# A change to a kernel

A Trainium2 kernel in Tile. Each change is traced through the code before it is run; then its result is given, and at the end why.

## The inputs

The reference program's inputs, by name, type and shape:

~~~text
x: float32 [1250, 512]
src: int32 [40000]
dst: int32 [40000]
L0_gnn_W_self: float32 [512, 512]
L0_gnn_W_neigh: float32 [512, 512]
L0_gnn_b: float32 [512]
L0_ffn_Wr_sp: float32 [512, 8]
L0_ffn_br_sp: float32 [8]
L0_ffn_Wr_fq: float32 [512, 8]
L0_ffn_br_fq: float32 [8]
L0_ffn_Ws1: float32 [512, 256]
L0_ffn_bs1: float32 [256]
L0_ffn_Ws2: float32 [256, 512]
L0_ffn_bs2: float32 [512]
L0_ffn_W1_sp: float32 [8, 512, 256]
L0_ffn_b1_sp: float32 [8, 256]
L0_ffn_W2_sp: float32 [8, 256, 512]
L0_ffn_b2_sp: float32 [8, 512]
L0_ffn_W1_fq: float32 [8, 512, 256]
L0_ffn_b1_fq: float32 [8, 256]
L0_ffn_W2_fq: float32 [8, 256, 512]
L0_ffn_b2_fq: float32 [8, 512]
L1_gnn_Wk: float32 [512, 256]
L1_gnn_bk: float32 [256]
L1_gnn_Wq: float32 [512, 256]
L1_gnn_bq: float32 [256]
L1_gnn_Wv: float32 [512, 256]
L1_gnn_bv: float32 [256]
L1_gnn_Wa: float32 [256, 512]
L1_gnn_ba: float32 [512]
L1_gnn_Wf: float32 [512, 512]
L1_gnn_bf: float32 [512]
L1_ffn_W_gate: float32 [512, 8]
L1_ffn_b_gate: float32 [8]
L1_ffn_W_thr: float32 [512, 1]
L1_ffn_b_thr: float32 [1]
L1_ffn_W_exp: float32 [8, 512, 512]
L1_ffn_b_exp: float32 [8, 512]
~~~

## The kernel

This version passes the check below. Parts that the changes do not touch are left out, as marked.

~~~python
from contextlib import ExitStack
import concourse.bass as bass
import concourse.tile as tile
from concourse import mybir
from concourse.bass import ds
from concourse.masks import make_identity
from concourse._compat import with_exitstack
FP = mybir.dt.float32
FR = mybir.dt.float32r
HP = mybir.dt.float16
I32 = mybir.dt.int32
U16 = mybir.dt.uint16
AF = mybir.ActivationFunctionType
OP = mybir.AluOpType
# ... lines 15 to 18 left out
N = 1250
D = 512
E = 8
H = 8
DK = 32
NE = 40000
TP = 125
NT = N // TP
KD = D // 128
S = 2 * NT
OV = 2 * E
NB = OV + 16 + 2 * E
# ... lines 31 to 38 stand in the diff
EC = NE // TP
CW = 14
W = 44
NC = N + W
BEHIND = 1
NSTEP = 2 * KD + NT * (2 * KD + 1)
MAGIC = 1.5 * 2.0 ** 23
@with_exitstack
def kernel_body(ctx: ExitStack, tc: tile.TileContext, a: dict, out: bass.AP):
    nc = tc.nc
    PS = bass.MemoryType.PSUM
    const = ctx.enter_context(tc.tile_pool(name="const", bufs=1))
    persist = ctx.enter_context(tc.tile_pool(name="persist", bufs=1))
    dram = ctx.enter_context(tc.tile_pool(name="dram", bufs=1, space=bass.MemoryType.DRAM))
    stage = ctx.enter_context(tc.tile_pool(name="stage", bufs=2))
    small = ctx.enter_context(tc.tile_pool(name="small", bufs=3))
    xnp = ctx.enter_context(tc.tile_pool(name="xnp", bufs=2))
    def tok(i):
        return slice(i * TP, (i + 1) * TP)
    def wide(i):
        return slice(i * TP, i * TP + 128)
    def split(hi, lo, src, engine=nc.vector):
        nc.scalar.copy(hi, src)
        engine.tensor_tensor(lo, src, hi.bitcast(FP), OP.subtract)
    def fill(s, *parts):
        at, shapes = 0, []
        for m in parts:
# ... lines 66 to 68 left out
            shapes.append((at, k, c))
            at += k * c
        return s, shapes
    def fetch(stage, *parts):
        return fill(stage.tile([128, KD * D], FP, name="ws", tag="ws"), *parts)
    def halves(fetched, pool, which=None, first=0, by_pool=False):
        s, shapes = fetched
        r = []
        for q, (at, k, c) in enumerate(shapes):
            if which in (None, q):
                hi, lo = (pool.tile([128, k, c], FR, name=f"{n}{first + q}", tag=f"{n}{first + q}") for n in ("wh", "wl"))
                split(hi, lo, s[:, at:at + k * c].rearrange("p (k c) -> p k c", k=k), nc.gpsimd if by_pool else nc.vector)
                r.append((hi, lo))
        return r
    def mm3(ps, lhs, rhs, start=True, stop=True):
        n = len(lhs)
        for q, ((lh, ll), (rh, rl)) in enumerate(zip(lhs, rhs)):
            nc.tensor.matmul(ps, lh, rh, start=start and q == 0, stop=False)
            nc.tensor.matmul(ps, lh, rl, start=False, stop=False)
            nc.tensor.matmul(ps, ll, rh, start=False, stop=stop and q == n - 1)
# ... lines 89 to 95 left out
    kept = const.tile([TP, NT, 2], FP, name="kept")
    Ysd = dram.tile([NB * 128, D], FP, name="Ysd")
# ... lines 98 to 111 left out
    slot_i = const.tile([TP, S], I32, name="slot_i")
    gate = const.tile([TP, S], FP, name="gate")
# ... lines 114 to 118 left out
    def stats(i, keep=None):
        st = small.tile([TP, 6], FP, name="st")
        nc.vector.bn_stats(st, x[:, i, :])
        mv = small.tile([TP, 2], FP, name="mv")
        nc.vector.bn_aggr(mv, st)
        both = small.tile([TP, 2], FP, name="both") if keep is None else keep[:, i, :]
        rstd, shift = both[:, 0:1], both[:, 1:2]
        nc.scalar.activation(rstd, mv[:, 1:2], AF.Sqrt, bias=eps)
        nc.vector.reciprocal(rstd, rstd)
        nc.vector.scalar_tensor_tensor(shift, mv[:, 0:1], -1.0, rstd, op0=OP.mult, op1=OP.mult)
        return rstd, shift
    def normed(i, scales, by_vector=False, pool=None):
        xn = (pool or xnp).tile([TP, D], FP, name="xn")
        if by_vector:
            nc.vector.tensor_scalar(xn, x[:, i, :], scales[0], scales[1], op0=OP.mult, op1=OP.add)
            return xn
        nc.scalar.activation(xn, x[:, i, :], AF.Identity, bias=scales[1], scale=scales[0])
        return xn
    def transposed(hi, lo, src, psum):
        pt = psum.tile([128, KD, TP], FP, name="pt", tag="sm")
        for k in range(KD):
            nc.tensor.transpose(pt[:, k, :], src[:, k * 128:(k + 1) * 128], ident[:TP, :TP])
        split(hi, lo, pt)
# ... lines 142 to 156 left out
    def spread(i, rows, xt, psum):
        xn = normed(i, stats(i))
# ... lines 159 to 171 left out
    def routed(i, xt, psum):
# ... lines 173 to 176 left out
        q = slice(2 * i, 2 * i + 2)
        w = [TP, 2, E]
        nc.vector.tensor_tensor(lgt[:, q], p[:TP, :2 * E].rearrange("p (s e) -> p s e", s=2), br, OP.add)
        nc.vector.tensor_reduce(gate[:, q], lgt[:, q], AX.X, OP.max)
        nc.vector.tensor_tensor(dif[:, q], lgt[:, q], gate[:, q, None].to_broadcast(w), OP.subtract)
        nc.vector.tensor_scalar(lgt[:, q], dif[:, q], 0.0, -float(E), op0=OP.is_equal, op1=OP.mult)
        nc.vector.tensor_tensor(lgt[:, q], lgt[:, q], e_i[:, None, :].to_broadcast(w), OP.add)
        nc.vector.tensor_reduce(gate[:, q], lgt[:, q], AX.X, OP.min)
        nc.vector.tensor_tensor(O[:, i].rearrange("p (s e) -> p s e", s=2), lgt[:, q],
                                gate[:, q, None].to_broadcast(w), OP.is_equal)
        yield
    def sm(psum, name):
        return psum.tile([128, BANK], FP, name=name, tag="sm")
    regs = const.tile([1, NG * GC + 1], I32, name="regs")
    gctx = ExitStack()
    gp = gctx.enter_context(tc.tile_pool(name="gp", bufs=1))
    rot = gctx.enter_context(tc.tile_pool(name="rot", bufs=2))
    pre_ctx = ExitStack()
    pre = pre_ctx.enter_context(tc.tile_pool(name="pre", bufs=1))
    ids_i = pre.tile([NG, 2, GE], I32, name="ids_i")
    nc.sync.dma_start(ids_i[:, 1, :], a["dst"].rearrange("(g e) -> g e", e=GE))
    nc.scalar.dma_start(ids_i[:, 0, :], a["src"].rearrange("(g e) -> g e", e=GE))
    ci = pre.tile([TP, NT * CW], I32, name="ci")
    nc.gpsimd.iota(ci, pattern=[[1, NT * CW]], base=0, channel_multiplier=0)
    cj = gp.tile([TP, NT * CW, GC], HP, name="cj")
    nc.vector.tensor_copy(cj, ci[:, :, None].to_broadcast([TP, NT * CW, GC]))
    C = gp.tile([126, NT, NC], FR, name="C")
    Js = [gp.tile([TP, NT, W, GC], HP, name=f"J{q}") for q in range(4)]
    for J in Js:
        nc.scalar.mul(J.rearrange("p a b c -> p (a b c)"), eps.to_broadcast([TP, NT * W * GC]), 0.0)
    for i in range(NT):
        (nc.scalar if i % 2 else nc.sync).dma_start(x[:, i, :], a["x"][tok(i), :])
    fetched = [fetch(stage, a[n]) for n in ("W_neighT", "W_selfT")]
# ... lines 210 to 216 stand in the diff
        fl = pre.tile([NG, GC + 2], FP, name="fl")
        nc.vector.tensor_copy(fl[:, :1], dst4[:, 0, 0:1])
        nc.vector.tensor_scalar(fl[:, 1:GC], dst4[:, 1:, 0], fl[:, 0:1], None, op0=OP.subtract)
        nc.vector.tensor_reduce(fl[:, GC:GC + 1], ids_i[:, 1, :], AX.X, OP.max)
        dl = pre.tile([NG, GE], FP, name="dl")
        dl4 = dl.rearrange("g (c e) -> g c e", e=TP)
        nc.vector.tensor_tensor(dl4, dst4, dst4[:, :, 0:1].to_broadcast([NG, GC, TP]), OP.subtract)
        ext = pre.tile([NG, 4], FP, name="ext")
        nc.vector.tensor_reduce(ext[:, 0:1], dl, AX.X, OP.max)
# ... lines 226 to 233 left out
        pf = pss.tile([1, GC + 2, NG], FP, name="pf", tag="sm")
        for q in range(GC + 2):
            nc.tensor.transpose(pf[:, q, :], fl[:, q:q + 1], ident[:NG, :NG])
        frow = pre.tile([1, GC + 2, NG], FP, name="frow")
        nc.vector.tensor_copy(frow, pf)
# ... lines 239 to 248 left out
        hi = pre.tile([NG, GE], FP, name="hi")
        nc.vector.tensor_scalar(hi, ids_i[:, 0, :], 1.0 / TP, -0.496, op0=OP.mult, op1=OP.add)
        nc.vector.tensor_scalar(hi, hi, MAGIC, MAGIC, op0=OP.add, op1=OP.subtract)
        lo = pre.tile([NG, GE], FP, name="lo")
        nc.vector.scalar_tensor_tensor(lo, hi, -float(TP), ids_i[:, 0, :], op0=OP.mult, op1=OP.add)
        nc.vector.scalar_tensor_tensor(dl, hi, float(CW), dl, op0=OP.mult, op1=OP.add)
# ... lines 255 to 261 left out
        wp = ph.enter_context(tc.tile_pool(name="wp", bufs=2))
# ... lines 263 to 265 left out
        def prepared(i):
            xn = normed(i, stats(i))
# ... lines 268 to 273 left out
        def steps():
            ws = []
            for f in fetched:
                hi, lo = (wp.tile([128, KD, D], FR, name=n, tag=n) for n in ("wh", "wl"))
                for k in range(KD):
                    part = f[0][:, k * D:(k + 1) * D]
# ... lines 280 to 315 left out
        with tc.If(bad_v == 0) as cond:
            with ExitStack() as arm:
                with tc.tile_pool(name="oh", bufs=4) as oh, \
                        tc.tile_pool(name="psc", bufs=4, space=PS) as psc:
                    work = steps()
                    why = dict(min_val=0, skip_runtime_bounds_check_because="checked before the branch")
                    def load_regs(at, n, engines, most):
                        _, v = nc.values_load_multi_w_load_instructions(
# ... lines 324 to 333 left out
                    for g in range(NG):
                        if g % 16 == 15 and g // 16 < 4:
                            clear(g // 16)
                        if g % 4 == 0:
                            base = load_regs(g // 2, 2, [PE, ACT], N - 1)
                            based = load_regs(NG // 2 + g // 2, 2, [DVE], N - 1)
# ... lines 340 to 342 left out
                        nc.vector.tensor_tensor(
                            J[:, :, :CW, :], cj.rearrange("p (i d) c -> p i d c", d=CW),
                            cells[:, 0, g, None, None, :].to_broadcast(shape), OP.is_equal)
                        L = oh.tile([TP, TP, GC], HP, name="L")
                        nc.vector.tensor_tensor(
                            L, cj[:, :TP], cells[:, 1, g, None, :].to_broadcast([TP, TP, GC]), OP.is_equal)
                        pc = psc.tile([TP, NT, W], FP, name="pc")
# ... lines 350 to 354 left out
                        todo.append((g, pc, (base, based)[g % 2][g % 4 // 2]))
                        if len(todo) > BEHIND:
                            merge(*todo.pop(0))
                        for _ in range((g + 1) * NSTEP // NG - g * NSTEP // NG):
                            next(work, None)
                    for t in todo:
                        merge(*t)
                    for _ in work:
                        pass
                fill(fetched[1][0], a["L0_ffn_Ws1"], a["L0_ffn_Ws2"])
# ... lines 365 to 372 stand in the diff
                            ni = min(4, NT - i0)
                            pt = psct.tile([128, 4, 126], FR, name="ptc")
                            for i in range(ni):
                                nc.tensor.transpose(pt[:, i, :], C[:, i0 + i, wide(j)], identr[:126, :126])
                            nc.scalar.activation(
                                ct[:, i0 * TP:(i0 + ni) * TP].rearrange("p (i q) -> p i q", q=TP),
                                pt[:TP, :ni, :TP].bitcast(FP), AF.Copy, accum_out=degs[:, b:b + 1])
                        nc.sync.dma_start(CTd[j], ct)
                        deg = small.tile([TP, 1], FP, name="deg")
                        nc.vector.tensor_reduce(deg, degs, AX.X, OP.add)
                        pa = sm(pss, "pa")
                        for i in range(NT):
                            for q, xw in enumerate((XWh, XWl)):
                                nc.tensor.matmul(pa, C[:TP, i, wide(j)], xw[:, i, :],
                                                 start=(i + q == 0), stop=(i + q == NT))
                            if i == NT // 2 and len(todo) > 1:
                                next(todo.pop(0), None)
                        for t in todo:
                            next(t)
                        todo.append(finish(j, pa[:TP], deg))
                        if j < NT - 1:
                            next(todo[-1])
        with cond.Else():
            with ExitStack() as arm:
                cp = arm.enter_context(tc.tile_pool(name="scp", bufs=1))
                psc = arm.enter_context(tc.tile_pool(name="spsc", bufs=1, space=PS))
                for _ in steps():
# ... lines 400 to 405 left out
                for q, n in enumerate(("src", "dst")):
                    nc.sync.dma_start(ids2[:, q, :], a[n].rearrange("(p c) -> p c", p=TP))
                nc.vector.tensor_copy(ids, ids2)
                cols_i = ints[:, 2 * EC:2 * EC + N + 6]
                nc.gpsimd.iota(cols_i, pattern=[[1, N + 6]], base=0, channel_multiplier=0)
                nc.vector.tensor_copy(cols[:, :N + 6], cols_i)
                oh = arm.enter_context(tc.tile_pool(name="soh", bufs=2))
                for q in range(4):
                    clear(q)
                for j in range(NT):
                    pc = psc.tile([TP, 3, BANK], FP, name="spc")
                    for c in range(EC):
                        od = oh.tile([TP, TP], HP, name="od")
                        nc.vector.tensor_scalar(od, cols[:, tok(j)], ids[:, 1, c:c + 1], None, op0=OP.is_equal)
                        os_ = flats[c % 2][:, :N]
                        nc.vector.tensor_scalar(os_, cols[:, :N], ids[:, 0, c:c + 1], None, op0=OP.is_equal)
                        for b in range(3):
                            w = min(BANK, N - b * BANK)
# ... lines 424 to 432 stand in the diff
                    pa = sm(pss, "spa")
                    for i in range(NT):
                        pt = sm(pss, "sptc")
                        both = xnp.tile([TP, D], FP, name="both", tag="xn")
                        cf, ci_ = both[:, :TP], both[:, 128:128 + TP]
                        nc.vector.tensor_copy(cf, ct[:, tok(i)])
                        nc.tensor.transpose(pt[:TP, :TP], cf, ident[:TP, :TP])
                        nc.vector.tensor_copy(ci_, pt[:TP, :TP])
                        for q, xw in enumerate((XWh, XWl)):
                            nc.tensor.matmul(pa[:TP], ci_, xw[:, i, :].bitcast(FP),
                                             start=(i + q == 0), stop=(i + q == NT))
                    parts = finish(j, pa[:TP], deg)
                    if j < NT - 1:
                        next(parts)
                        next(parts)
                    if j < NT - 2:
                        next(parts)
                fill(fetched[1][0], a["L0_ffn_Ws1"], a["L0_ffn_Ws2"])
    def stacked_rows(pool, rows, name):
        n = sum(r.shape[0] for r in rows)
        s = xnp.tile([n, D], FP, name="stk", tag="xn")
# ... lines 454 to 457 left out
        t = pool.tile([96, D], FR, name=name)
        nc.vector.memset(t.bitcast(FP), 0.0)
        for q in (0, 64):
            nc.scalar.copy(t[q:q + n], s)
        nc.vector.tensor_tensor(t[32:32 + n], s, t[:n].bitcast(FP), OP.subtract)
        return t
    def stacked_gates(pool, G, n, psum, name):
        t = pool.tile([96, NP], FR, name=name)
        nc.gpsimd.memset(t.bitcast(FP), 0.0)
        for i0 in range(0, NT, 4):
            ni = min(4, NT - i0)
            pt = psum.tile([128, BANK], FP, name="ptg", tag="sm")
            for i in range(ni):
                nc.tensor.transpose(pt[:n, tok(i)], G[:, i0 + i, :], ident[:TP, :TP])
            src, c = pt[:n, :ni * TP], slice(i0 * TP, (i0 + ni) * TP)
            for q in range(2):
                nc.scalar.copy(t[32 * q:32 * q + n, c], src)
# ... lines 475 to 483 stand in the diff
        b1 = bp.tile([128, 2 * E + 1, 2], FP, name="b1")
        nc.sync.dma_start(b1, a["b1_rows"].rearrange("e p m -> p e m"))
        list_i = bp.tile([128, NB], I32, name="list_i")
        regs2 = bp.tile([1, 9], I32, name="regs2")
        hsh, hsl = (bp.tile([128, 2, NU * 256], FR, name=n) for n in ("hsh", "hsl"))
        def rows_of(cols):
            xg = ep.tile([128, 2, D], FR, name="xg", tag="xg", bufs=4)
            for q in range(2):
                nc.gpsimd.indirect_dma_start(xg[:, q, :].bitcast(FP), None, xnd[:, :],
                                             bass.IndirectOffsetOnAxis(ap=cols[:, q:q + 1], axis=0))
            return xg
        def turned(xg):
            xs = [ep.tile([128, KD, 256], FR, name=f"xs{q}", tag=f"xs{q}") for q in range(2)]
            for b in range(2):
                pt = pss.tile([128, KD, 128], FR, name="ptx", tag="sm")
                for k in range(KD):
                    nc.tensor.transpose(pt[:, k, :], xg[:, b, k * 128:(k + 1) * 128], identr)
                split(*(t[:, :, b * 128:(b + 1) * 128] for t in xs), pt.bitcast(FP))
            return xs
        def first_product(xs, w1, bias, h=None, lo=nc.vector):
            hh, hl = h or (ep.tile([128, 2, 256], FR, name=n, tag=n) for n in ("hh", "hl"))
            for m in range(2):
                p = sm(pss, "ph")
                f = slice(m * 128, (m + 1) * 128)
                mm3(p[:, :256], [(w1[0][:, k, f], w1[1][:, k, f]) for k in range(KD)],
                    [(xs[0][:, k, :], xs[1][:, k, :]) for k in range(KD)])
                g = ep.tile([128, 256], FP, name="g", tag="g")
                nc.scalar.activation(g, p[:, :256], AF.Gelu, bias=bias[:, m:m + 1])
                nc.vector.tensor_copy(hh[:, m, :], g)
                lo.tensor_tensor(hl[:, m, :], g, hh[:, m, :].bitcast(FP), OP.subtract)
            return hh, hl
        def second_product(h, w2, dst):
            y = ep.tile([128, 2, D], FP, name="y", tag="y")
# ... lines 517 to 529 left out
        def shared_in(u):
            us = slice(u * 256, (u + 1) * 256)
            xs = turned(units.pop(0))
            return lambda: first_product(xs, ws1, b1[:, 0, :], (hsh[:, :, us], hsl[:, :, us]), nc.gpsimd if u < 2 else nc.vector)
        def shared_out(i):
            p = sm(pss, "psh")
            nc.tensor.matmul(p, Gs[:, wide(i)], b2s, start=True, stop=False)
            mm3(p, [(hsh[:, m, wide(i)], hsl[:, m, wide(i)]) for m in range(2)],
                [(ws2[0][:, m, :], ws2[1][:, m, :]) for m in range(2)], start=False)
            nc.vector.tensor_tensor(x[:, i, :], x[:, i, :], p[:TP], OP.add)
# ... lines 540 to 542 left out
        fr = ph.enter_context(ExitStack())
        fp = fr.enter_context(tc.tile_pool(name="fp", bufs=1))
# ... lines 545 to 578 left out
        with tc.high_priority():
            O8 = O[:, :NT].rearrange("p i (s e) -> p (i s) e", s=2)
            pr = pss.tile([TP, NT + 1, 2 * E], FP, name="prk", tag="sm")
# ... lines 582 to 608 left out
            first = fp.tile([TP, 2, S], FP, name="first")
# ... lines 610 to 630 left out
        with tc.high_priority(2000):
# ... lines 632 to 638 left out
            num = fp.tile([1, 9], FP, name="num")
# ... lines 640 to 658 left out
        def of_any(ex, st):
            bias = ep.tile([128, 2], FP, name="bias", tag="bias")
# ... lines 661 to 673 left out
        def bring(z):
            return weights(z) + (rows_of(list_i[:, block(z):block(z) + 2]),)
        def gather(i):
            yg = ep.tile([TP, D], FP, name="yg", tag="yg", bufs=3)
# ... lines 678 to 681 left out
        got = [bring(z) for z in range(3)]
        def first(z):
            xs = turned(got[z][2])
            w1, = halves(got[z][0], ep, 0, by_pool=z == 0)
            return lambda: first_product(xs, w1, got[z][1])
        nxt = first(0)
        n_ov = nc.values_load(regs2[0:1, 0:1], max_val=8, **why)
        with tc.For_i(1, n_ov, 1) as k:
            ex = nc.values_load(regs2[0:1, ds(k + 1, 1)], engines=SPe, max_val=2 * E - 1, **why)
            f, bias = of_any(ex, stage)
            cur = ep.tile([128, 2], I32, name="cur", tag="cur")
            nc.vector.tensor_copy(cur, list_i[:, ds(k * 2 + OV, 2)])
            v1, v2 = halves(f, ep)
            second_product(first_product(turned(rows_of(cur)), v1, bias), v2, Ysd[ds((k * 2 + OV) * 128, 256), :])
        ws2, = halves(f_sh, bp, 1, by_pool=True)
        h = nxt()
        nxt = first(1)
        n = len(order)
        done = 0
        for z in range(n):
            if z + 3 < n:
                got.append(bring(z + 3))
            w2, = halves(got[z][0], ep, 1)
            if z + 1 < n:
                h1 = nxt()
            if z + 2 < n:
                nxt = first(z + 2)
            second_product(h, w2, Ysd[block(z) * 128:(block(z) + 2) * 128, :])
            h = h1
            if z == 2:
                Gs, b2s = biases()
            if z > E + 1 and done < NT:
                for i in range(done, min(NT, done + 2)):
                    gather(i)
# ... lines 716 to 904 stand in the diff
        pss = ph.enter_context(tc.tile_pool(name="lps", bufs=8, space=PS))
        fetched = [fetch(stage, a["L1_ffn_W_exp"][e]) for e in range(2)]
        E1 = E + 1
        wg_s = lp.tile([128, KD, E1], FP, name="wg_s")
        nc.sync.dma_start(wg_s[:, :, :E], a["L1_ffn_W_gate"].rearrange("(k p) e -> p k e", p=128))
        nc.sync.dma_start(wg_s[:, :, E:], a["L1_ffn_W_thr"].rearrange("(k p) e -> p k e", p=128))
        wg = [lp.tile([128, (KD - 1) * E1 + 128], FR, name=f"wg{q}") for q in range(2)]
        for t in wg:
            nc.gpsimd.memset(t[:, KD * E1:].bitcast(FP), 0.0)
        split(wg[0][:, :KD * E1], wg[1][:, :KD * E1], wg_s.rearrange("p k e -> p (k e)"))
        bg = lp.tile([TP, E1], FP, name="bg")
        nc.sync.dma_start(bg[:, :E], a["L1_ffn_b_gate"][None, :].to_broadcast([TP, E]))
        nc.sync.dma_start(bg[:, E:], a["L1_ffn_b_thr"][None, :].to_broadcast([TP, 1]))
        bexp = stacked_rows(lp, [a["L1_ffn_b_exp"]], "bexp")
        xTh, xTl = (lp.tile([128, KD, NP], FR, name=n) for n in ("gxTh", "gxTl"))
        for t in (xTh, xTl):
            nc.gpsimd.memset(t[:, :, N:].bitcast(FP), 0.0)
# ... lines 922 to 930 stand in the diff
            transposed(xTh[:, :, tok(i)], xTl[:, :, tok(i)], xn, pss)
# ... lines 932 to 938 stand in the diff
        W1 = lp.tile([TP, NT, E1], FP, name="W1")
        nc.vector.tensor_tensor(W1, pl, bg[:, None].to_broadcast([TP, NT, E1]), OP.add)
        mx = lp.tile([TP, NT], FP, name="gmx")
        wide8 = [TP, NT, E]
        nc.vector.tensor_reduce(mx, W1[:, :, :E], AX.X, OP.max)
        nc.vector.tensor_tensor(W1[:, :, :E], W1[:, :, :E], mx[:, :, None].to_broadcast(wide8), OP.subtract)
        nc.vector.tensor_scalar(W1[:, :, E:], W1[:, :, E:], -1.0, None, op0=OP.mult)
        nc.scalar.activation(W1, W1, AF.Exp)
        den = lp.tile([TP, NT], FP, name="gden")
        nc.vector.tensor_reduce(den, W1[:, :, :E], AX.X, OP.add)
        nc.vector.reciprocal(den, den)
        thr = lp.tile([TP, NT], FP, name="thr")
        nc.vector.tensor_scalar(thr[:, :, None], W1[:, :, E:], 1.0, None, op0=OP.add)
        nc.vector.reciprocal(thr, thr)
        nc.vector.tensor_scalar(thr, thr, 0.25, None, op0=OP.mult)
        G = lp.tile([TP, NT, E], FP, name="gG")
        nc.vector.tensor_tensor(G, W1[:, :, :E], den[:, :, None].to_broadcast(wide8), OP.mult)
        nc.vector.tensor_tensor(G, G, thr[:, :, None].to_broadcast(wide8), OP.subtract)
        nc.vector.tensor_scalar(G, G, 0.0, None, op0=OP.max)
        nc.vector.tensor_reduce(den, G, AX.X, OP.add)
        nc.vector.scalar_tensor_tensor(den, den, 0.0, den, op0=OP.is_equal, op1=OP.add)
        nc.vector.reciprocal(den, den)
        nc.vector.tensor_tensor(G, G, den[:, :, None].to_broadcast(wide8), OP.mult)
        def expert(e, w, i):
            p = sm(pss, "pe")
            mm3(p, [(xTh[:, k, wide(i)], xTl[:, k, wide(i)]) for k in range(KD)],
                [(w[0][:, k, :], w[1][:, k, :]) for k in range(KD)])
            nc.vector.scalar_tensor_tensor(x[:, i, :], p[:TP], G[:, i, e:e + 1], x[:, i, :], op0=OP.mult, op1=OP.add)
        for e in range(E):
            if e + 1 < E:
                if e > 0:
                    fetched.append(fetch(stage, a["L1_ffn_W_exp"][e + 1]))
            for i in range(NT):
                expert(e, w, i)
                if i == 2 and e + 1 < E:
                    nxt = halves(fetched[e + 1], wp)[0]
# ... lines 975 to 1014 left out
~~~

## The check

Each version is built for the chip and then run in the instruction-level simulator with its race detector on. The run must end, and the outputs must be finite and agree with the reference within bounds. A version can fail by a data race, a semaphore race, a deadlock, NaN or inf, wrong values, a read of memory that it has not written, or a refusal by the build. The simulator fills memory that was never written with NaN and refuses most reads of bytes that still belong to an earlier tile. Tile gives a tile its slot at its first write; tiles of one tag take their slots in the order in which the code first writes them, while other ready work may be reordered; a deadlock over slots is found when the kernel is built.

## Change 1, to the kernel above

~~~diff
--- before.py
+++ after.py
@@ -31,8 +31,7 @@
 EPS = 1e-5
 BANK = 512
 NU = 5
-NP = 1254
-SP = 418
+NP = 1256
 GE = 500
 NG = NE // GE
 GC = GE // TP
@@ -210,7 +209,7 @@
     b_gnn0 = gp.tile([TP, D], FP, name="b_gnn0")
     nc.gpsimd.dma_start(b_gnn0, a["L0_gnn_b"][None, :].to_broadcast([TP, D]))
     nc.gpsimd.memset(C.bitcast(FP), 0.0)
-    CTd = dram.tile([NT, TP, NP], U16, name="CTd")
+    CTd = dram.tile([NT, TP, N], U16, name="CTd")
     with gctx as ph:
         pss = ph.enter_context(tc.tile_pool(name="pss", bufs=4, space=PS))
         dst4 = ids_i[:, 1, :].rearrange("g (c e) -> g c e", e=TP)
@@ -365,8 +364,7 @@
                 with tc.tile_pool(name="ctp", bufs=2) as ctp, tc.tile_pool(name="psct", bufs=4, space=PS) as psct:
                     todo = []
                     for j in range(NT):
-                        ct = ctp.tile([TP, NP], U16, name="ct")
-                        nc.vector.memset(ct[:, N:], 0)
+                        ct = ctp.tile([TP, N], U16, name="ct")
                         degs = small.tile([TP, 3], FP, name="degs")
                         nc.vector.memset(degs, 0.0)
                         for b, i0 in enumerate(range(0, NT, 4)):
@@ -424,9 +422,8 @@
                             nc.tensor.matmul(pc[:, b, :w], od, os_[:, b * BANK:b * BANK + w],
                                              start=(c == 0), stop=(c == EC - 1))
                     flat = pc.rearrange("p b c -> p (b c)")[:, :N]
-                    ct = cp.tile([TP, NP], U16, name="sct")
-                    nc.vector.memset(ct[:, N:], 0)
-                    nc.vector.tensor_copy(ct[:, :N], flat)
+                    ct = cp.tile([TP, N], U16, name="sct")
+                    nc.vector.tensor_copy(ct, flat)
                     nc.sync.dma_start(CTd[j], ct)
                     deg = small.tile([TP, 1], FP, name="sdeg")
                     nc.vector.tensor_reduce(deg, ct, AX.X, OP.add)
@@ -475,9 +472,10 @@
             nc.vector.tensor_tensor(t[64:64 + n, c], src, t[:n, c].bitcast(FP), OP.subtract)
         return t
     MID = 4
+    bctx, psctx = ExitStack(), ExitStack()
+    bp = bctx.enter_context(tc.tile_pool(name="bp", bufs=1))
+    pss = psctx.enter_context(tc.tile_pool(name="bps", bufs=8, space=PS))
     with ExitStack() as ph:
-        bp = ph.enter_context(tc.tile_pool(name="bp", bufs=1))
-        pss = ph.enter_context(tc.tile_pool(name="bps", bufs=8, space=PS))
         stage2 = ph.enter_context(tc.tile_pool(name="bstage", bufs=2))
         stages = [stage2, stage2, stage, stage]
         ep = ph.enter_context(tc.tile_pool(name="ep", bufs=2))
@@ -716,189 +714,236 @@
                 done += 2
             if z % 3 == 2 and z > 2 and z // 3 <= MID:
                 shared_out(z // 3 - 1)
-        for i in range(MID, NT):
-            shared_out(i)
-    THIRDS = [(0, 500, 4), (500, 376, 3), (875, 376, 3)]
+        held = list(range(MID, NT))
+    THIRDS = [(0, 500, 4), (500, 500, 4), (1000, 250, 2)]
+    COLS = [500, 500, 256]
     Qd = dram.tile([2, H * DK, NP], FP, name="Qd")
     Kd = dram.tile([2, H * DK, NP], FP, name="Kd")
-    with ExitStack() as ph:
-        ap = ph.enter_context(tc.tile_pool(name="ap", bufs=1))
-        KS = ap.tile([96, H, NP], FR, name="KS")
-        V = ap.tile([TP, NT, H // 2, 3, DK], FP, name="V")
-        nc.gpsimd.memset(V[:, :, :, 1, :], 1.0)
-        with ExitStack() as fr:
-            fp = fr.enter_context(tc.tile_pool(name="dfp", bufs=1))
-            f2 = fr.enter_context(tc.tile_pool(name="df2", bufs=3))
-            pss = fr.enter_context(tc.tile_pool(name="dps", bufs=8, space=PS))
-            f_qk = fetch(stage, a["L1_gnn_Wq"], a["L1_gnn_Wk"])
-            f_v = fetch(stage, a["L1_gnn_Wv"])
-            bqk = fp.tile([128, 2, 2], FP, name="bqk")
-            nc.sync.dma_start(bqk[:, 0, :], a["bq_cols"])
-            nc.sync.dma_start(bqk[:, 1, :], a["bk_cols"])
-            bv = fp.tile([TP, H * DK], FP, name="bv")
-            nc.sync.dma_start(bv, a["L1_gnn_bv"][None, :].to_broadcast([TP, H * DK]))
-            xTh, xTl = (fp.tile([128, KD, NP], FR, name=n) for n in ("dxTh", "dxTl"))
-            for t in (xTh, xTl):
-                nc.gpsimd.memset(t[:, :, N:].bitcast(FP), 0.0)
-            def queries_keys(c0):
-                c = slice(c0, c0 + SP)
-                xs = [(xTh[:, k, c], xTl[:, k, c]) for k in range(KD)]
-                for q, dst in ((1, Kd), (0, Qd)):
-                    for m in range(2):
-                        f = slice(m * 128, (m + 1) * 128)
-                        p = sm(pss, "pqk")
-                        mm3(p[:, :SP], [(wqk[q][0][:, k, f], wqk[q][1][:, k, f]) for k in range(KD)], xs)
-                        hi, lo = (f2.tile([128, SP], FR, name=n) for n in ("qh", "ql"))
-                        b = bqk[:, q, m:m + 1]
-                        nc.scalar.activation(hi, p[:, :SP], AF.Identity, bias=b)
-                        nc.vector.scalar_tensor_tensor(lo, p[:, :SP], b, hi.bitcast(FP), op0=OP.add, op1=OP.subtract)
-                        for z, t in enumerate((hi, lo)):
-                            nc.sync.dma_start(dst[z, f, c], t.bitcast(FP))
-                    if q == 1:
-                        for z, h in enumerate((0, 1, 0)):
-                            nc.sync.dma_start(KS[z * DK:(z + 1) * DK, :, c].bitcast(FP),
-                                              Kd[h, :, c].rearrange("(h p) c -> p h c", p=DK))
-            def values(i):
-                p = sm(pss, "pv")
-                mm3(p[:, :H * DK], [(xTh[:, k, wide(i)], xTl[:, k, wide(i)]) for k in range(KD)],
-                    [(wv[0][:, k, :], wv[1][:, k, :]) for k in range(KD)])
-                pairs = dict(q=2, d=DK)
-                nc.vector.tensor_tensor(V[:, i, :, 0::2, :], p[:TP, :H * DK].rearrange("p (h q d) -> p h q d", **pairs),
-                                        bv.rearrange("p (h q d) -> p h q d", **pairs), OP.add)
-            done = 0
-            for i in range(NT):
-                yg = f2.tile([TP, D], FP, name="yg")
-                c = 2 * i + 1
-                nc.gpsimd.indirect_dma_start(yg, None, Ysd[:, :],
-                                             bass.IndirectOffsetOnAxis(ap=slot_i[:, c:c + 1], axis=0))
-                nc.vector.scalar_tensor_tensor(x[:, i, :], yg, gate[:, c:c + 1], x[:, i, :], op0=OP.mult, op1=OP.add)
-                xn = normed(i, stats(i), pool=f2)
-                transposed(xTh[:, :, tok(i)], xTl[:, :, tok(i)], xn, pss)
-                nc.gpsimd.tensor_tensor(x[:, i, :], x[:, i, :], xn, OP.add)
-                if i == 0:
-                    wqk = halves(f_qk, fp)
-                    wv, = halves(f_v, fp, first=2)
-                if i in (3, 6, 9):
-                    queries_keys((i // 3 - 1) * SP)
-                    for t in range(done, i if i < NT - 1 else NT):
-                        values(t)
-                    done = i
-        ep = ph.enter_context(tc.tile_pool(name="dep", bufs=2))
-        e1 = ph.enter_context(tc.tile_pool(name="de1", bufs=1))
-        psc = ph.enter_context(tc.tile_pool(name="dpsc", bufs=3, space=PS))
-        pso = ph.enter_context(tc.tile_pool(name="dpso", bufs=2, space=PS))
-        ba = e1.tile([128, KD], FP, name="ba")
-        nc.sync.dma_start(ba, a["ba_cols"])
-        bf = e1.tile([TP, D], FP, name="bf")
-        nc.sync.dma_start(bf, a["L1_gnn_bf"][None, :].to_broadcast([TP, D]))
-        def queries(t, pr):
+    dend = dram.tile([2, 2, 2, 2000], FP, name="dend")
+    vctx, actx = ExitStack(), ExitStack()
+    vp = vctx.enter_context(tc.tile_pool(name="vp", bufs=1, side="right"))
+    V = vp.tile([TP, NT, H // 2, 3, DK], FP, name="V")
+    nc.gpsimd.memset(V[:, :, :, 1, :], 1.0)
+    with ExitStack() as fr:
+        f2 = fr.enter_context(tc.tile_pool(name="df2", bufs=3, side="right"))
+        fp = fr.enter_context(tc.tile_pool(name="dfp", bufs=1, side="right"))
+        f_v = fetch(stage, a["L1_gnn_Wv"])
+        f_qk = fetch(stage, a["L1_gnn_Wq"], a["L1_gnn_Wk"])
+        bqk = fp.tile([128, 2, 2], FP, name="bqk")
+        nc.sync.dma_start(bqk[:, 0, :], a["bq_cols"])
+        nc.sync.dma_start(bqk[:, 1, :], a["bk_cols"])
+        bv = fp.tile([TP, H * DK], FP, name="bv")
+        nc.sync.dma_start(bv, a["L1_gnn_bv"][None, :].to_broadcast([TP, H * DK]))
+        xTh, xTl = (fp.tile([128, KD, NP], FR, name=n) for n in ("dxTh", "dxTl"))
+        for t in (xTh, xTl):
+            nc.gpsimd.memset(t[:, :, N:].bitcast(FP), 0.0)
+        def bring(i):
+            yg = f2.tile([TP, D], FP, name="yg")
+            c = 2 * i + 1
+            nc.gpsimd.indirect_dma_start(yg, None, Ysd[:, :],
+                                         bass.IndirectOffsetOnAxis(ap=slot_i[:, c:c + 1], axis=0))
+            nc.vector.scalar_tensor_tensor(x[:, i, :], yg, gate[:, c:c + 1], x[:, i, :], op0=OP.mult, op1=OP.add)
+            xn = normed(i, stats(i), pool=f2)
+            nc.gpsimd.tensor_tensor(x[:, i, :], x[:, i, :], xn, OP.add)
+            return xn
+        def queries_keys(t):
             c0, n, _ = THIRDS[t]
-            q = ep.tile([96, 2, BANK], FR, name="QS", tag="QS")
-            for z, h in enumerate((0, 0, 1)):
-                nc.sync.dma_start(q[z * DK:(z + 1) * DK, :, :n].bitcast(FP),
-                                  Qd[h, pr * 64:(pr + 1) * 64, c0:c0 + n].rearrange("(h p) c -> p h c", p=DK))
-            return q
-        def counts(t, j):
-            c0, n, _ = THIRDS[t]
-            ct = ep.tile([TP, BANK], U16, name="ct", tag="ct", bufs=14)
-            nc.sync.dma_start(ct[:, :n], CTd[j, :, c0:c0 + n])
-            return ct
-        steps = [(t, pr, j) for t in range(3) for pr in range(H // 2) for j in range(NT)]
-        QSs, CTs, num, den, oT, o1 = {}, {}, {}, {}, {}, {}
-        QSs[0, 0] = queries(0, 0)
-        for j in range(NT):
-            CTs[0, j] = counts(0, j)
-        f = fetch(stage, a["L1_gnn_Wa"])
-        wa, = halves(f, e1)
-        f = fetch(stage, a["L1_gnn_Wf"])
-        wf, = halves(f, e1, first=1)
-        def score(s):
-            t, pr, j = steps[s]
-            c0, n, _ = THIRDS[t]
-            if j == 2:
-                nxt = (t, pr + 1) if pr < 3 else (t + 1, 0)
-                if nxt[0] < 3:
-                    QSs[nxt] = queries(*nxt)
-            if pr == 3 and t < 2 and j >= 2:
-                CTs[t + 1, j - 2] = counts(t + 1, j - 2)
-            if pr == 0 and t > 0 and j < 2:
-                CTs[t, 8 + j] = counts(t, 8 + j)
-            p = psc.tile([128, 2, BANK], FP, name="sc")
-            for q in range(2):
-                nc.tensor.matmul(p[:, q, :n], KS[:, 2 * pr + q, wide(j)], QSs[t, pr][:, q, :n], start=True, stop=True)
-            ex = ep.tile([TP, 2, BANK], FP, name="ex", tag="ex", bufs=4)
-            nc.scalar.activation(ex[:, :, :n], p[:TP, :, :n], AF.Exp, scale=float(DK) ** -0.5)
-            nc.vector.scalar_tensor_tensor(ex[:, :, :n], ex[:, :, :n], 3.0e38,
-                                           CTs[t, j][:, None, :n].to_broadcast([TP, 2, n]), op0=OP.min, op1=OP.mult)
-            return ex
-        def weighed(t, pr, po):
-            n = THIRDS[t][1]
-            m = pr // 2
-            if pr % 2 == 0:
-                num[m] = e1.tile([128, BANK], FP, name=f"num{m}", tag="num")
-                den[m] = e1.tile([128, BANK], FP, name=f"den{m}", tag="den")
-            for q in range(2):
-                r = slice((pr % 2 * 2 + q) * DK, (pr % 2 * 2 + q + 1) * DK)
-                v, w = (po[(3 * q + z) * DK:(3 * q + z + 1) * DK, :n] for z in (0, 1 - 2 * q))
-                nc.scalar.activation(num[m][r, :n], v, AF.Relu)
+            w = COLS[t]
+            c = slice(c0, c0 + n)
+            xs = [(xTh[:, k, c0:c0 + w], xTl[:, k, c0:c0 + w]) for k in range(KD)]
+            for q, dst in ((1, Kd), (0, Qd)):
+                for m in range(2):
+                    f = slice(m * 128, (m + 1) * 128)
+                    p = sm(pss, "pqk")
+                    mm3(p[:, :w], [(wqk[q][0][:, k, f], wqk[q][1][:, k, f]) for k in range(KD)], xs)
+                    hi, lo = (f2.tile([128, 500], FR, name=nm, bufs=2)[:, :n] for nm in ("qh", "ql"))
+                    b = bqk[:, q, m:m + 1]
+                    nc.scalar.activation(hi, p[:, :n], AF.Identity, bias=b)
+                    nc.vector.scalar_tensor_tensor(lo, p[:, :n], b, hi.bitcast(FP), op0=OP.add, op1=OP.subtract)
+                    for z, s in enumerate((hi, lo)):
+                        nc.sync.dma_start(dst[z, f, c], s.bitcast(FP))
+                if q == 1:
+                    for z, h in enumerate((0, 1, 0)):
+                        nc.sync.dma_start(KS[z * DK:(z + 1) * DK, :, c].bitcast(FP),
+                                          Kd[h, :, c].rearrange("(h p) c -> p h c", p=DK))
+        def values(i):
+            p = sm(pss, "pv")
+            mm3(p[:, :H * DK], [(xTh[:, k, wide(i)], xTl[:, k, wide(i)]) for k in range(KD)],
+                [(wv[0][:, k, :], wv[1][:, k, :]) for k in range(KD)])
+            pairs = dict(q=2, d=DK)
+            nc.vector.tensor_tensor(V[:, i, :, 0::2, :], p[:TP, :H * DK].rearrange("p (h q d) -> p h q d", **pairs),
+                                    bv.rearrange("p (h q d) -> p h q d", **pairs), OP.add)
+        for i in held[:3]:
+            shared_out(i)
+        del held[:3]
+        ready = [bring(i) for i in range(2)]
+        wv, = halves(f_v, fp, first=2)
+        wqk = halves(f_qk, fp, by_pool=True)
+        waiting = []
+        for i in range(NT):
+            if held:
+                shared_out(held.pop(0))
+                if not held:
+                    bctx.close()
+            if i + 2 < NT:
+                ready.append(bring(i + 2))
+            transposed(xTh[:, :, tok(i)], xTl[:, :, tok(i)], ready[i], pss)
+            waiting.append(i)
+            if i in (3, 7, 9):
+                if i == 3:
+                    ap = actx.enter_context(tc.tile_pool(name="ap", bufs=2))
+                    KS = ap.tile([96, H, NP], FR, name="KS", bufs=1)
+                    nc.gpsimd.memset(KS[:, :, N:].bitcast(FP), 0.0)
+                queries_keys(THIRDS.index(next(t for t in THIRDS if t[0] + t[1] == (i + 1) * TP)))
+            while len(waiting) > (0 if i == NT - 1 else 1):
+                values(waiting.pop(0))
+    psctx.close()
+    octx, lctx = ExitStack(), ExitStack()
+    e1 = octx.enter_context(tc.tile_pool(name="de1", bufs=1, side="right"))
+    e2 = octx.enter_context(tc.tile_pool(name="de2", bufs=2, side="right"))
+    psc = lctx.enter_context(tc.tile_pool(name="dpsc", bufs=3, space=PS))
+    pso = lctx.enter_context(tc.tile_pool(name="dpso", bufs=2, space=PS))
+    def queries(t, pr):
+        c0, n, _ = THIRDS[t]
+        q = ap.tile([96, 2, BANK], FR, name="QS", tag="QS")
+        if COLS[t] > n:
+            nc.gpsimd.memset(q[:, :, n:COLS[t]].bitcast(FP), 0.0)
+        for z, h in enumerate((0, 0, 1)):
+            nc.sync.dma_start(q[z * DK:(z + 1) * DK, :, :n].bitcast(FP),
+                              Qd[h, pr * 64:(pr + 1) * 64, c0:c0 + n].rearrange("(h p) c -> p h c", p=DK))
+        return q
+    def counts(t, j):
+        c0, n, _ = THIRDS[t]
+        ct = ap.tile([TP, 500], U16, name="ct", tag="ct", bufs=14)
+        nc.sync.dma_start(ct[:, :n], CTd[j, :, c0:c0 + n])
+        return ct
+    steps = [(t, pr, j) for t in range(3) for pr in range(H // 2) for j in range(NT)]
+    QSs, CTs, num, den, oT, o1 = {}, {}, {}, {}, {}, {}
+    QSs[0, 0] = queries(0, 0)
+    for j in range(NT):
+        CTs[0, j] = counts(0, j)
+    f_a = fetch(stage, a["L1_gnn_Wa"])
+    f_f = fetch(stage, a["L1_gnn_Wf"])
+    ba = e1.tile([128, KD], FP, name="ba")
+    nc.sync.dma_start(ba, a["ba_cols"])
+    bf = e1.tile([TP, D], FP, name="bf")
+    nc.sync.dma_start(bf, a["L1_gnn_bf"][None, :].to_broadcast([TP, D]))
+    def score(s):
+        t, pr, j = steps[s]
+        c0, n, _ = THIRDS[t]
+        if j == 2:
+            nxt = (t, pr + 1) if pr < 3 else (t + 1, 0)
+            if nxt[0] < 3:
+                QSs[nxt] = queries(*nxt)
+        if pr == 3 and t < 2 and j >= 2:
+            CTs[t + 1, j - 2] = counts(t + 1, j - 2)
+        if pr == 0 and t > 0 and j < 2:
+            CTs[t, 8 + j] = counts(t, 8 + j)
+        p = psc.tile([128, 2, BANK], FP, name="sc")
+        w = COLS[t]
+        for q in range(2):
+            nc.tensor.matmul(p[:, q, :w], KS[:, 2 * pr + q, wide(j)], QSs[t, pr][:, q, :w], start=True, stop=True)
+        ex = ex_pool.tile([TP, 2, BANK], FP, name="ex", tag="ex")
+        nc.scalar.activation(ex[:, :, :n], p[:TP, :, :n], AF.Exp, scale=float(DK) ** -0.5)
+        nc.vector.scalar_tensor_tensor(ex[:, :, :n], ex[:, :, :n], 3.0e38,
+                                       CTs[t, j][:, None, :n].to_broadcast([TP, 2, n]), op0=OP.min, op1=OP.mult)
+        return ex
+    def weighed(t, pr, po):
+        n = THIRDS[t][1]
+        m = pr // 2
+        if pr % 2 == 0:
+            num[m] = e1.tile([128, 500], FP, name=f"num{m}", tag="num", bufs=2)
+            den[m] = e1.tile([128, 500], FP, name=f"den{m}", tag="den", bufs=2)
+        for q in range(2):
+            r = slice((pr % 2 * 2 + q) * DK, (pr % 2 * 2 + q + 1) * DK)
+            v, w = (po[(3 * q + z) * DK:(3 * q + z + 1) * DK, :n] for z in (0, 1 - 2 * q))
+            nc.scalar.activation(num[m][r, :n], v, AF.Relu)
+            if t < 2:
+                nc.scalar.copy(den[m][r, :n], w)
+                nc.sync.dma_start(dend[0, t, m, None, (2 * (pr % 2) + q) * 500:(2 * (pr % 2) + q + 1) * 500], den[m][r, :n][:1])
+            else:
                 nc.vector.tensor_scalar(den[m][r, :n], w, 1.2e-38, None, op0=OP.max)
-        def shares(t, m):
-            n = THIRDS[t][1]
-            if m == 0:
-                oT[t] = [e1.tile([128, 2, BANK], FR, name=f"oT{q}", tag=f"oT{q}") for q in range(2)]
+    def shares(t, m):
+        n = THIRDS[t][1]
+        if m == 0:
+            oT[t] = [e1.tile([128, 2, 500], FR, name=f"oT{q}", tag=f"oT{q}") for q in range(2)]
+        if t < 2:
+            sq = e2.tile([TP, 16], FP, name="sq", tag="sq")
+            nc.sync.dma_start(sq, dend[0, t, m].rearrange("(a b) -> a b", b=16))
+            nc.vector.tensor_scalar(sq, sq, 1.2e-38, None, op0=OP.max)
+            nc.vector.reciprocal(sq, sq)
+            nc.sync.dma_start(dend[1, t, m].rearrange("(a b) -> a b", b=16), sq)
+            for h in range(4):
+                nc.sync.dma_start(den[m][h * DK:(h + 1) * DK], dend[1, t, m, None, h * 500:(h + 1) * 500].to_broadcast([DK, 500]))
+            nc.gpsimd.tensor_tensor(num[m], num[m], den[m], OP.mult)
+        else:
             nc.vector.reciprocal(den[m][:, :n], den[m][:, :n])
             nc.vector.tensor_tensor(num[m][:, :n], num[m][:, :n], den[m][:, :n], OP.mult)
-            nc.scalar.copy(oT[t][0][:, m, :n], num[m][:, :n])
-            nc.gpsimd.tensor_tensor(oT[t][1][:, m, :n], num[m][:, :n], oT[t][0][:, m, :n].bitcast(FP), OP.subtract)
-        def out_a(t, f):
-            c0, n, _ = THIRDS[t]
-            if f == 0:
-                o1[t] = [e1.tile([128, KD, 504], FR, name=f"o1{q}", tag=f"o1{q}") for q in range(2)]
-            p = pso.tile([128, BANK], FP, name="pa", tag="po")
-            fs = slice(f * 128, (f + 1) * 128)
-            mm3(p[:, :n], [(wa[0][:, m, fs], wa[1][:, m, fs]) for m in range(2)],
-                [(oT[t][0][:, m, :n], oT[t][1][:, m, :n]) for m in range(2)])
-            g = ep.tile([128, BANK], FP, name="g1", tag="g1")
-            nc.scalar.activation(g[:, :n], p[:, :n], AF.Relu, bias=ba[:, f:f + 1])
-            hi, lo = (o[:, f, :n] for o in o1[t])
-            nc.vector.tensor_copy(hi, g[:, :n])
-            nc.gpsimd.tensor_tensor(lo, g[:, :n], hi.bitcast(FP), OP.subtract)
-        def out_f(t, u):
-            i = THIRDS[t][0] // TP + u
-            p = pso.tile([128, BANK], FP, name="pf", tag="po")
-            mm3(p[:TP], [tuple(o[:, k, u * TP:(u + 1) * TP] for o in o1[t]) for k in range(KD)],
-                [(wf[0][:, k, :], wf[1][:, k, :]) for k in range(KD)])
-            r = ep.tile([TP, D], FP, name="r", tag="r")
-            nc.vector.tensor_tensor(r, p[:TP], bf, OP.add)
-            nc.vector.scalar_tensor_tensor(x[:, i, :], r, 0.0, x[:, i, :], op0=OP.max, op1=OP.add)
-            stats(i, kept)
-        AHEAD = 2
-        exs = {s: score(s) for s in range(AHEAD)}
-        later = []
-        for s, (t, pr, j) in enumerate(steps):
-            if s + AHEAD < len(steps):
-                exs[s + AHEAD] = score(s + AHEAD)
-            n = THIRDS[t][1]
-            if j == 0:
-                po = pso.tile([128, BANK], FP, name="po", tag="po")
-            for q in range(2):
-                nc.tensor.matmul(po[q * 64:(q + 1) * 64, :n], V[:, j, pr, q:q + 2, :], exs[s][:, q, :n],
-                                 start=(j == 0), stop=(j == NT - 1))
-            del exs[s]
-            if j == NT - 1:
-                weighed(t, pr, po)
-                if pr % 2:
-                    shares(t, pr // 2)
-                if pr == 3:
-                    later = [[(out_a, f) for f in range(KD)], [(out_f, u) for u in range(2)],
-                             [(out_f, u) for u in range(2, THIRDS[t][2])]]
-                    tt = t
-                elif later:
-                    for fn, u in later.pop(0):
-                        fn(tt, u)
-        for part in later:
-            for fn, u in part:
-                fn(tt, u)
+        nc.scalar.copy(oT[t][0][:, m, :n], num[m][:, :n])
+        (nc.gpsimd if t < 2 else nc.vector).tensor_tensor(
+            oT[t][1][:, m, :n], num[m][:, :n], oT[t][0][:, m, :n].bitcast(FP), OP.subtract)
+    def out_a(t, f, bank):
+        n, w = THIRDS[t][1], COLS[t]
+        if f == 0:
+            o1[t] = [e1.tile([128, KD, 504], FR, name=f"o1{q}", tag=f"o1{q}") for q in range(2)]
+            for o in o1[t]:
+                nc.gpsimd.memset(o[:, :, n:n + 4].bitcast(FP), 0.0)
+        p = bank("pa")
+        fs = slice(f * 128, (f + 1) * 128)
+        mm3(p[:, :n], [(wa[0][:, m, fs], wa[1][:, m, fs]) for m in range(2)],
+            [(oT[t][0][:, m, :n], oT[t][1][:, m, :n]) for m in range(2)])
+        g = e2.tile([128, 500], FP, name="g1", tag="g1")
+        nc.scalar.activation(g[:, :n], p[:, :n], AF.Relu, bias=ba[:, f:f + 1])
+        hi, lo = (o[:, f, :n] for o in o1[t])
+        nc.vector.tensor_copy(hi, g[:, :n])
+        nc.gpsimd.tensor_tensor(lo, g[:, :n], hi.bitcast(FP), OP.subtract)
+    def out_f(t, u, bank):
+        i = THIRDS[t][0] // TP + u
+        p = bank("pf")
+        mm3(p, [tuple(o[:, k, u * TP:u * TP + 128] for o in o1[t]) for k in range(KD)],
+            [(wf[0][:, k, :], wf[1][:, k, :]) for k in range(KD)])
+        r = e2.tile([TP, D], FP, name="r", tag="r")
+        nc.vector.tensor_tensor(r, p[:TP], bf, OP.add)
+        nc.vector.scalar_tensor_tensor(x[:, i, :], r, 0.0, x[:, i, :], op0=OP.max, op1=OP.add)
+        stats(i, kept)
+    def bank(name):
+        return pso.tile([128, BANK], FP, name=name, tag="po")
+    AHEAD = 2
+    ex_pool = lctx.enter_context(tc.tile_pool(name="dex", bufs=4))
+    exs = {s: score(s) for s in range(AHEAD)}
+    later = []
+    for s, (t, pr, j) in enumerate(steps):
+        if s == 4:
+            wa, = halves(f_a, e1, by_pool=True)
+        if s == 8:
+            wf, = halves(f_f, e1, first=1, by_pool=True)
+        if s + AHEAD < len(steps):
+            exs[s + AHEAD] = score(s + AHEAD)
+        n = THIRDS[t][1]
+        if j == 0:
+            po = bank("po")
+        for q in range(2):
+            nc.tensor.matmul(po[q * 64:(q + 1) * 64, :n], V[:, j, pr, q:q + 2, :], exs[s][:, q, :n],
+                             start=(j == 0), stop=(j == NT - 1))
+        del exs[s]
+        if j == NT - 1:
+            weighed(t, pr, po)
+            if pr % 2:
+                shares(t, pr // 2)
+            if later:
+                for fn, u in later.pop(0):
+                    fn(tt, u, bank)
+            if pr == 3:
+                later = [[]] * t + [[(out_a, f) for f in range(KD)], [(out_f, u) for u in range(2)],
+                                    [(out_f, u) for u in range(2, THIRDS[t][2])]]
+                tt = t
+    for part in later:
+        for fn, u in part:
+            fn(tt, u, bank)
+    lctx.close()
+    actx.close()
+    octx.close()
+    vctx.close()
     with ExitStack() as ph:
         lp = ph.enter_context(tc.tile_pool(name="lp", bufs=1))
         wp = ph.enter_context(tc.tile_pool(name="lwp", bufs=2))
@@ -922,9 +967,9 @@
         lgT = lp.tile([E1, NP], FP, name="glgT")
         def gates(c0):
             p = sm(pss, "pg")
-            mm3(p[:, :SP], [tuple(t[:, k * E1:k * E1 + 128] for t in wg) for k in range(KD)],
-                [(xTh[:, k, c0:c0 + SP], xTl[:, k, c0:c0 + SP]) for k in range(KD)])
-            nc.scalar.copy(lgT[:, c0:c0 + SP], p[:E1, :SP])
+            mm3(p[:, :418], [tuple(t[:, k * E1:k * E1 + 128] for t in wg) for k in range(KD)],
+                [(xTh[:, k, c0:c0 + 418], xTl[:, k, c0:c0 + 418]) for k in range(KD)])
+            nc.scalar.copy(lgT[:, c0:c0 + 418], p[:E1, :418])
         fx = ph.enter_context(tc.tile_pool(name="fx", bufs=3))
         for i in range(NT):
             xn = normed(i, (kept[:, i, 0:1], kept[:, i, 1:2]), i % 2, fx)
@@ -932,7 +977,7 @@
             if i == 1:
                 w = halves(fetched[0], wp)[0]
             if i in (3, 6, 9):
-                gates((i // 3 - 1) * SP)
+                gates((i // 3 - 1) * 418)
         pl = pss.tile([TP, NT, E1], FP, name="gpl", tag="sm")
         for i in range(NT):
             nc.tensor.transpose(pl[:, i, :], lgT[:, tok(i)], ident[:E1, :E1])
~~~

### Trace

1. Hunks in order.
- Constants: NP goes from 1254 to 1256 and `SP` is removed.
- `CTd`, `ct` and `sct` shrink to N columns and their tail memsets go.
- `bp` and `bps` move to `bctx` and `psctx`; `shared_out(4..9)` moves to the next phase as `held`.
- Attention is rewritten: THIRDS 500/500/250, `COLS`, `dend` in DRAM, right-side pools `vp`, `df2`, `dfp`, `de1`, `de2`, left pools `ap` and `dex`, and a new schedule for `later`.
- `gates` uses the literal 418.

2. Does a reader of `CTd` need columns past 1250? `counts` reads `CTd[j, :, c0:c0 + n]`, whose ends are 500, 1000 and 1250. The normal arm writes `ct` in blocks `i0*TP:(i0+ni)*TP`: 0:500, 500:1000, 1000:1250. The other arm writes all of it with `tensor_copy(ct, flat)`. No column is left unwritten.

3. Is `SP` still used? Every printed use became 418 or `COLS`; `SPe` is another name. `gates` ends at 836+418 = 1254, inside `lgT` and `xTh` (1256), and the transposes read `lgT` to 1250. Closed.

4. Do the pools close in stack order?
- `ph` closes `ep` and `stage2` above `bp`. `vp`, `df2` and `dfp` go to the right side.
- `held` is [4..9]; three are done before the loop and `del held[:3]` leaves [7,8,9]. Trips i=0, 1, 2 pop them, and `bctx.close()` runs at i=2. `ap` opens at i=3 on the space freed.
- `fr` ends before `psctx.close()`; then `de1`, `de2` open above `vp`, and `dex` above `ap`. The closes run `lctx`, `actx`, `octx`, `vctx`, each in reverse order.
- `shared_out` reads `hsh`, `hsl` and `ws2`, all from `bp`. `Gs` and `b2s` come from `biases()`, whose definition and pool are left out, so that point cannot be decided here.

5. Is `x[:, i]` complete before `bring(i)` normalises it? `bring(0)` and `bring(1)` touch tiles whose `shared_out` ran before (i < MID). `bring(4)` runs at i=2, after `shared_out(4)`. `bring(7)` runs at i=5, after trip 0 did 7, and `bring(9)` at i=7, after trip 2 did 9. The order holds.

6. Can the tag `xn` in `df2` (3 slots) lock up? At trip i the live ones are i, i+1 and i+2. `bring(3)` at i=1 needs slot 0, read by `transposed(... ready[0])` in trip 0 and by the gpsimd add. Both were issued earlier, so it is released.

7. Do `queries_keys` and `values` read written columns?
- At i=3, (i+1)*125 = 500 selects t=0; i=7 selects 1; i=9 selects 2.
- For t=2, w=256 reads `xTh` 1000:1256, whose 1250:1256 comes from the memset `xTh[:, :, N:]`.
- `values` lags by one: `values(0)` at i=1 reads 0:128, tile 1 being written. `values(9)` reads 1125:1253, the tail being zero.
- `KS` 1250:1256 is set by the gpsimd memset, the rest by the three DMA groups.

8. `QS` for t=2: `memset(q[:, :, 250:256])`, then DMAs fill :250 on three blocks of 32 partitions. The matmul reads :256. In PSUM, `sc` takes two banks times 3 and `po` 2, which is 8. `exp` reads :n only.

9. The `dend` round trip. For t<2, `weighed` copies the denominator rows to `den[m][r]` and writes its first row to `dend[0,t,m]` at h*500, with h = 0, 1 at even pr and 2, 3 at odd. `shares` at odd pr reads 2000 values as [125,16], all four rows written. The reciprocal goes to `dend[1,t,m]`, and four broadcasts of [32,500] refill `den`. DRAM tiles are tracked as `Kd` is. After `max` 1.2e-38 the reciprocal is about 8.3e37, finite. Gpsimd multiplies SBUF tiles only; the PSUM reads stay on ScalarE and VectorE, as the Trainium skill's PSUM page requires (GpSimd cannot touch PSUM).

10. `out_f` reads `u*125:u*125+128`: u=3 ends at 503, u=1 of t=2 at 253. The memset covers 500:504 and 250:254. `mm3(p, ...)` writes 128 rows and the reader takes :TP. Closed.

11. The schedule of `later` against `oT` (one slot per tag).
- t=0 sets it at pr=3. At t=1, pr=0 runs `out_a(0)`; pr=1 runs `shares(1,0)` after it, then `out_f`.
- t=1, pr=3 sets `[[]] + [...]`. At t=2, pr=0 pops the empty list. At pr=1, `shares(2,0)` is issued first and writes `oT[2]`; only then is `out_a(1)` issued, which reads `oT[1]`.
- So the first write of `oT[2]` waits for readers issued later. Does that close a cycle? `out_a(1)` needs `oT[1]` (written at t=1), `o1` (freed by `out_f(0)` at t=1, pr=1 and 2), `g1`, and two `po` slots. Those slots come after po(2,0) and po(2,1), which are freed by `weighed`, and `weighed` writes only `num` and `den`.
- `num` and `den` have two slots: t=2, m=0 takes those of t=1, m=0, read in `shares(1,0)`. Nothing here needs `oT[2]`.
- The blocked copy on ScalarE can be passed by `out_a(1)`'s ready activation, since a slot is given at first write and the two write tiles of different tags and share no data. The inversion costs a stall, not a cycle.

12. Do all late parts run? At t=2, pr=3 the last `out_f(1)` pops with tt still 1; then `tt = t`, and the tail loop runs `out_a(2)` and `out_f(2, 0..1)`. All ten x tiles and `kept` are written.

13. Stage slots: `f_v`, `f_qk`, then `f_a`, `f_f` reuse them after `halves(f_v)` and `halves(f_qk)`; those two are read at s=4 and s=8, before the first `out_a` at t=1. No cycle.

14. Space at i=3. `ap`: 40192 + 8192 + about 14336 = 62720. Right side: 15360 + 20352 + about 65800 = about 101500. Together about 164200 of about 212,800. `stage` adds 16384, `xnp` 4096, and `x` 20480 if it is always resident, leaving about 7.6 KB for the small constants. The left-out lines prevent an exact total; the printed constants are a few KB.

15. Weighing: no printed line yields a certain fault. The riskiest new access is `oT[2]` written ahead of `out_a(1)`; it is closed by the independence of `out_a(1)` from it. Residual risks are that slot order (D), SBUF space (H) and the unseen pool of `Gs`. The forecast is a pass.

Verdict before the run: it passes the check (chance of passing: 69 in 100).

### Result

The version passed the check.

## Why change 1 passed

A near version read memory that it had not written, or went out of bounds:

~~~text
RuntimeError: Attempt to read data for sbuf tensor kept_82 (id: 10) accessed memory that's uninitialized
~~~

From that version to this one:

~~~diff
--- before.py
+++ after.py
@@ -931,11 +931,11 @@
             if pr % 2:
                 shares(t, pr // 2)
-            if pr == 3:
-                later = [[], [(out_a, f) for f in range(KD)] , [(out_f, u) for u in range(2)],
-                         [(out_f, u) for u in range(2, THIRDS[t][2])]]
-                tt = t
-            elif later:
+            if later:
                 for fn, u in later.pop(0):
                     fn(tt, u, bank)
+            if pr == 3:
+                later = [[]] * t + [[(out_a, f) for f in range(KD)], [(out_f, u) for u in range(2)],
+                                    [(out_f, u) for u in range(2, THIRDS[t][2])]]
+                tt = t
     for part in later:
         for fn, u in part:
~~~

The riskiest place is the bookkeeping of `later`, because only `out_f` writes `kept`, through `stats(i, kept)`, and `normed(i, (kept[:, i, 0:1], ...))` reads all ten tiles.

The near version queued four parts, `[]`, `out_a` and two `out_f` lists, but popped them only under `elif later`, at pr 0, 1 and 2 of the next third. At pr 3 `later` was overwritten, so the second `out_f` list was lost: u=2, 3 of t=0 (tiles 2, 3) and of t=1 (tiles 6, 7). All four parts of t=2 ran, in the tail loop. The message names `kept_82` as uninitialized; that the read is of tile 2 first is likely, since the message gives no index.

This version pops before it refills, so pr 3 also pops. t=0 queues three parts (`[[]] * 0`), run at pr 0 to 2; t=1 queues four, run at pr 0 to 3; the tail runs those of t=2. `tt` changes only after the pop, so the last `out_f` of t=1 still uses tt=1.

The kernel before the change had the same `elif later`, protected by queuing exactly three parts. The deciding rule, every byte written before it is read, comes from the message; the counts come from the code.

On a chip. No chip run of this version is shown, and a pass in the simulator leaves that open.

The trace in hindsight. The decisive step is 12, with the schedule in step 11: it counts the pops, notes that the last `out_f(1)` pops "with tt still 1", and concludes that all ten x tiles and `kept` are written. No step's conclusion is found false; the wording of step 3 is too narrow, since in `queries_keys` some uses of `SP` became `n` from `THIRDS` or the literal 500, not only 418 or `COLS`.

Step 4 on `Gs` and `b2s`, and the total in step 14, rested on left-out lines. The pass settles for this build that the space fits, that `oT[2]` ahead of `out_a(1)` makes no slot cycle, and that `Gs` and `b2s` are readable in the moved `shared_out`.

To carry over. When a software-pipelined list of deferred work gains an entry, count the pops between two refills and check whether the refill overwrites what is left. Check also that the index used by the last pop (`tt` here) changes only after it.
